# Four-layer transformer decoder with varied attention, cross-attention and expert feed-forward blocks

A Trainium2 kernel in Tile, and a series of changes to it. Each change is traced through the code, then its result is given.

The kernel holds 8192 tokens of width 128 in SBUF as 16 chunks of 512, the tiles `X[c]`, and takes them through a sequence of attention, cross-attention and feed-forward steps that update `X` in place. TensorE does projections, scores, transposes and expert products into PSUM banks from two pools of five and three buffers; VectorE and ScalarE evacuate the banks, and with GpSimd they mask, exponentiate, normalise and add. Most of the larger intermediate tiles come from tagged slots listed in `SPACES`, mostly two per tag, and a new tile waits until the readers of the tile that held its slot are done. `pipelined` and the loop of `mha` write the code of neighbouring chunks interleaved so that engines overlap. The order between engines follows from the recorded reads and writes of each tile; no semaphore is written by hand.

## The inputs

The reference program's inputs, by name, type and shape:

~~~text
x: float32 [128, 64, 128]
ctx_1024: float32 [128, 64, 128]
mask_BxS2_ik0: int32 [128, 64]
mask_Bx1xSxS2_bk0: bool [128, 1, 64, 64]
L0_attn_gate_w: float32 [128, 8]
L0_attn_gate_b: float32 [8]
L0_attn_w1: float32 [8, 128, 512]
L0_attn_b1: float32 [8, 512]
L0_attn_w2: float32 [8, 512, 128]
L0_attn_b2: float32 [8, 128]
L0_xattn_Wq: float32 [128, 128]
L0_xattn_bq: float32 [128]
L0_xattn_Wk: float32 [128, 128]
L0_xattn_bk: float32 [128]
L0_xattn_Wv: float32 [128, 128]
L0_xattn_bv: float32 [128]
L0_ffn_W1: float32 [512, 128]
L0_ffn_b1: float32 [512]
L0_ffn_W2: float32 [128, 512]
L0_ffn_b2: float32 [128]
L1_attn_Wq: float32 [128, 128]
L1_attn_Wk: float32 [128, 128]
L1_attn_Wv: float32 [128, 128]
L1_attn_Wo: float32 [128, 128]
L1_attn_lambda_q1: float32 [8]
L1_attn_lambda_k1: float32 [8]
L1_attn_lambda_q2: float32 [8]
L1_attn_lambda_k2: float32 [8]
L1_xattn_W_q: float32 [128, 128]
L1_xattn_W_k: float32 [128, 128]
L1_xattn_W_v: float32 [128, 128]
L1_xattn_b_v: float32 [128]
L1_xattn_W_o: float32 [128, 128]
L1_xattn_b_o: float32 [128]
L1_ffn_router_w: float32 [32, 128]
L1_ffn_router_b: float32 [32]
L1_ffn_weights1: float32 [32, 128, 32]
L1_ffn_bias1: float32 [32, 32]
L1_ffn_weights2: float32 [32, 32, 128]
L1_ffn_bias2: float32 [32, 128]
L2_attn_Wq: float32 [128, 128]
L2_attn_Wk: float32 [64, 128]
L2_attn_Wv: float32 [64, 128]
L2_attn_Wo: float32 [128, 128]
L2_attn_bo: float32 [128]
L2_xattn_q_w: float32 [128, 128]
L2_xattn_q_b: float32 [128]
L2_xattn_k_w: float32 [128, 128]
L2_xattn_k_b: float32 [128]
L2_xattn_v_w: float32 [128, 128]
L2_xattn_v_b: float32 [128]
L2_ffn_dw_kernel: float32 [128, 1, 3]
L2_ffn_dw_bias: float32 [128]
L2_ffn_pw_w: float32 [128, 128]
L2_ffn_pw_b: float32 [128]
L2_ffn_router_w: float32 [8, 128]
L2_ffn_router_b: float32 [8]
L2_ffn_expert_w: float32 [8, 128, 128]
L2_ffn_expert_b: float32 [8, 128]
L2_ffn_out_w: float32 [128, 128]
L2_ffn_out_b: float32 [128]
L2_ffn_norm_w: float32 [128]
L2_ffn_ff_down_w: float32 [32, 128]
L2_ffn_ff_down_b: float32 [32]
L2_ffn_ff_up_w: float32 [128, 32]
L2_ffn_ff_up_b: float32 [128]
L3_attn_W_qkva: float32 [384, 128]
L3_attn_gamma: float32 [128]
L3_xattn_Wq: float32 [128, 128]
L3_xattn_bq: float32 [128]
L3_xattn_Wk: float32 [128, 128]
L3_xattn_bk: float32 [128]
L3_xattn_Wv: float32 [128, 128]
L3_xattn_bv: float32 [128]
L3_xattn_Wo: float32 [128, 128]
L3_xattn_bo: float32 [128]
L3_ffn_wg: float32 [128, 8]
L3_ffn_W1: float32 [8, 128, 512]
L3_ffn_b1: float32 [8, 512]
L3_ffn_W2: float32 [8, 512, 128]
L3_ffn_b2: float32 [8, 128]
~~~

## The kernel

This version passes the check below. Parts that the changes do not touch are left out, as marked.

~~~python
import math
from contextlib import ExitStack
import numpy as np
import concourse.bass as bass
import concourse.tile as tile
from concourse import mybir
from concourse.masks import make_identity
from concourse._compat import with_exitstack
F32 = mybir.dt.float32
BF16 = mybir.dt.bfloat16
I32 = mybir.dt.int32
U8 = mybir.dt.uint8
AF = mybir.ActivationFunctionType
ALU = mybir.AluOpType
AX = mybir.AxisListType
PSUM = bass.MemoryType.PSUM
DRAM = bass.MemoryType.DRAM
P = 128
B, S, D = 128, 64, 128
NTOK = B * S
TPC = 4
CT = TPC * P
BPC = CT // S
NC = NTOK // CT
H, HD = 16, 8
FF, FK = 512, 4
E8, E32 = 8, 32
CAP = int(NTOK / E8 * 1.25) + 1
RT = 11
RP = -(-CAP // RT)
RCAP = RT * RP
LAMBDA_INIT = 0.8 - 0.6 * math.exp(-0.3 * 1)
LN_EPS = 1e-5
NEG = -1e30
SELBIG = float(2.0**100)
RSQRT_SEED = 1597463007.0
SPACES = {
    "wts": (8 * P, 3), "tab": (1024, 2), "h": (8 * 512, 2), "e": (2048, 2),
    "xT": (512, 2), "r": (512, 3), "qT": (512, 2), "kT": (BPC * (S + 2), 2), "o": (512, 2), "oT": (512, 2),
    "tmp": (512, 2), "t1": (256, 2), "ye": (512, 2),
}
LAYER_WEIGHTS = ["l0x", "l0f", "l1a", "l1x", "l1f", "l2a", "l2x", "l2f", "l3a", "l3x"]
def _rope_tables():
# ... lines 44 to 52 left out
    rows = [np.tile(t.T, (H, 1)) for t in (c * sc, s * sc, c * (1.0 / sc), s * (1.0 / sc))]
    return np.stack(rows, 1).astype(f32)
def _constants():
# ... lines 56 to 62 left out
    rev8 = np.broadcast_to(E8 - np.arange(E8), (P, E8)).astype(f32)
    rev32 = np.broadcast_to(E32 - np.arange(E32), (P, E32)).astype(f32)
    iota8 = np.broadcast_to(np.arange(E8), (P, E8)).astype(f32)
    out["small"] = np.concatenate([hmask, vm2, rev8, rev32, iota8], 1)
    g, r = p // 32, p % 32
    at = r[:, None] + 32 * np.arange(2)[None]
    idh = (at[:, :, None] == k).astype(f32)
    keep = (k < at[:, :, None]) | ((at[:, :, None] == 0) & (k == 0))
    causal = np.where(keep, 0.0, NEG).astype(f32)
    slopes = 2.0 ** -(4 * g[:, None] + np.arange(4)[None] + 1.0)
    dist = np.abs(at[:, :, None] - k)
    alibi = -dist[:, :, None, :] * slopes[:, None, :, None]
    neg = -(r[:, None] % 16 == np.arange(16)[None]).astype(f32)
    one = (r[:, None] == np.arange(32)[None]).astype(f32)
    out["half"] = np.concatenate([idh.reshape(P, -1), causal.reshape(P, -1), alibi.reshape(P, -1).astype(f32), neg, one], 1)
    out["rope"] = _rope_tables()
    rot = np.zeros((P, P), f32)
    rot[np.arange(1, P, 2), np.arange(0, P, 2)] = -1.0
    rot[np.arange(0, P, 2), np.arange(1, P, 2)] = 1.0
    tri = (p[:, None] < p[None]).astype(f32)
    out["sq"] = np.stack([rot, tri, np.ones((P, P), f32)], 1)
    sel = np.zeros((P, 8, P), f32)
    for j in range(8):
        for e in range(4):
            sel[4 * j + e, j, 32 * e : 32 * e + 32] = SELBIG
    out["sel"] = sel
    return out
_SMALL = {}
_o = 0
for _n, _w in (("hmask", 4), ("vm2", 2), ("rev8", 8), ("rev32", 32), ("iota8", 8)):
    _SMALL[_n] = (_o, _o + _w)
    _o += _w
def _square(w):
    return w.reshape(P, -1, P)
def _tall(w):
    return w.reshape(-1, P, P).transpose(1, 0, 2)
_WEIGHTS = {
    "l0x": lambda i: [_square(i[f"L0_xattn_W{n}"]) for n in "qkv"],
    "l0f": lambda i: [_square(i["L0_ffn_W1"].T), _tall(i["L0_ffn_W2"].T)],
    "l1a": lambda i: [_square(i[f"L1_attn_W{n}"].T) for n in "qkvo"] + [_square(i["L1_attn_Wq"]), _square(i["L1_attn_Wk"])],
    "l1x": lambda i: [_square(i[f"L1_xattn_W_{n}"]) for n in "qkvo"],
    "l1f": lambda i: [
        _square(i["L1_ffn_weights1"].transpose(1, 0, 2).reshape(P, E32 * 32)),
        _tall(i["L1_ffn_weights2"].reshape(E32 * 32, D)),
    ],
    "l2a": lambda i: [_square(i["L2_attn_Wq"].T)]
# ... lines 109 to 120 left out
_NBLOCKS = {"l0x": 3, "l0f": 8, "l1a": 6, "l1x": 4, "l1f": 16, "l2a": 4, "l2x": 3, "l2f": 11, "l3a": 3, "l3x": 4}
_COLS = [
# ... lines 123 to 127 left out
    ("l1xbv", 1, lambda i: i["L1_xattn_b_v"][:, None]),
    ("l1fb1", 8, lambda i: i["L1_ffn_bias1"].reshape(8, P).T),
    ("l2xbq", 1, lambda i: i["L2_xattn_q_b"][:, None]),
    ("l2xbk", 1, lambda i: i["L2_xattn_k_b"][:, None]),
# ... lines 132 to 146 left out
_ROWS = [
# ... lines 148 to 161 left out
_ROW_WIDTH = {"gateb": 8, "l1frb": 32, "l2frb": 8, "lam": 32}
# ... lines 163 to 168 left out
_COL_AT, _NCOL = _spans([(n, w) for n, w, _ in _COLS])
_ROW_AT, _NROW = _spans([(n, _ROW_WIDTH.get(n, P)) for n, _ in _ROWS])
# ... lines 171 to 186 left out
def tile_decoder(ctx: ExitStack, tc: tile.TileContext, a, out):
    nc = tc.nc
    const = ctx.enter_context(tc.tile_pool(name="const", bufs=1))
    slots = ctx.enter_context(tc.tile_pool(name="slots", bufs=1))
    space = ctx.enter_context(tc.tile_pool(name="space", bufs=2))
    sm = ctx.enter_context(tc.tile_pool(name="sm", bufs=2))
    psA = ctx.enter_context(tc.tile_pool(name="psA", bufs=5, space=PSUM))
    psB = ctx.enter_context(tc.tile_pool(name="psB", bufs=3, space=PSUM))
    dram = ctx.enter_context(tc.tile_pool(name="dram", bufs=1, space=DRAM))
    mm = nc.tensor.matmul
    V, A, G = nc.vector, nc.scalar, nc.gpsimd
# ... lines 198 to 200 left out
    def resident(name, shape, src, eng=None):
        t = const.tile(shape, F32, tag=name, name=name)
        (eng or nc.sync).dma_start(out=t, in_=src)
        return t
    def work(tag, shape=(P, 512), name=None, dt=F32):
        width, bufs = SPACES[tag]
        t = space.tile([P, width], F32, tag=tag, name=name or tag, bufs=bufs)
        n = math.prod(shape[1:])
        t = t if dt == F32 else t.bitcast(dt)
        t = t[: shape[0], :n]
        if len(shape) > 2:
            ax = "abcd"[: len(shape) - 1]
            t = t.rearrange(f"p ({' '.join(ax)}) -> p {' '.join(ax)}", **dict(zip(ax[1:], shape[2:])))
        return t
    X = [const.tile([P, TPC, D], F32, tag=f"x{c}", name=f"x{c}") for c in range(NC)]
# ... lines 216 to 219 left out
    def slot(n, shape, name):
        return slots.tile(list(shape), F32, tag=f"slot{n}", name=name)
# ... lines 222 to 234 left out
    W = {}
    def load_weights(n):
        if 0 < n < 11:
# ... lines 238 to 243 left out
            W[n] = parts[0] if len(parts) == 1 else parts
    def table(name, shape, src):
        t = work("tab", shape, name)
        nc.sync.dma_start(out=t, in_=src)
        return t
    def col(n):
        return cols[:, _COL_AT[n][0] : _COL_AT[n][1]]
    def row(n):
        return rows[:, _ROW_AT[n][0] : _ROW_AT[n][1]]
    def sc(n):
        return small[:, _SMALL[n][0] : _SMALL[n][1]]
    ident = const.tile([P, P], F32, tag="ident", name="ident")
    make_identity(nc, ident)
    def bank(name):
        return psB.tile([P, 512], F32, tag="m", name=name)
    def wide(name):
        return psA.tile([P, 512], F32, tag="s", name=name)
    def transposed(src, name, bias=None, scale=None, pad=False):
        ps = bank(f"{name}_ps")
        for t in range(TPC):
            nc.tensor.transpose(ps[:, t * P : (t + 1) * P], src[:, t, :], ident)
        dst = work(name)
        if bias is not None:
            A.activation(dst, ps, AF.Identity, bias=bias)
        elif scale is not None:
            A.activation(dst, ps, AF.Identity, scale=scale)
        else:
            A.copy(dst, ps)
        return dst
    def rsqrt(v, n, name):
        y = sm.tile([P, n], F32, tag=f"rsy{n}", name=f"{name}_y")
        u = sm.tile([P, n], F32, tag=f"rsu{n}", name=f"{name}_u")
        b = sm.tile([P, n], I32, tag=f"rsb{n}", name=f"{name}_b")
# ... lines 277 to 283 left out
    def layernorm(c, r, store=False):
        st = sm.tile([P, TPC, 6], F32, tag="lnst", name="lnst")
        mv = sm.tile([P, TPC, 2], F32, tag="lnmv", name="lnmv")
        for t in range(TPC):
            V.bn_stats(st[:, t, :], r[:, t, :])
        for t in range(TPC):
            V.bn_aggr(mv[:, t, :], st[:, t, :])
        v = sm.tile([P, TPC], F32, tag="lnv", name="lnv")
        V.tensor_scalar(v, mv[:, :, 1], LN_EPS, None, ALU.add)
        y = rsqrt(v, TPC, "ln")
        for t in range(TPC):
            G.tensor_scalar(X[c][:, t, :], r[:, t, :], mv[:, t, 0:1], y[:, t : t + 1], ALU.subtract, ALU.mult)
        if store:
            nc.sync.dma_start(out=out_v[c], in_=X[c])
    def with_bias(c, name):
        xb = work("r", (P, TPC, D), "xb")
        G.tensor_tensor(xb, X[c], row(name)[:, None, :].to_broadcast([P, TPC, D]), ALU.add)
        return xb
    def add_norm(c, y, base=None):
        r = work("r", (P, TPC, D)) if base is None else base
        V.tensor_tensor(r, y.rearrange("p (t d) -> p t d", t=TPC), X[c] if base is None else base, ALU.add)
        layernorm(c, r)
    def pipelined(items, first, second):
        state = None
        for i in items:
            new = first(i)
            if state is not None:
                second(*state)
            state = (i, new)
        second(*state)
    def first_of(l, n, revn, shape, name, s=None, oh=None):
        m = sm.tile([*shape, 1], F32, tag=f"fo_m{shape[1]}_{n}", name=f"{name}_m")
        full = [*shape, n]
        V.tensor_reduce(m[:, :, 0], l, AX.X, ALU.max)
        if s is None:
            s = sm.tile(full, F32, tag=f"fo_s{shape[1]}_{n}", name=f"{name}_s")
            oh = sm.tile(full, F32, tag=f"fo_o{shape[1]}_{n}", name=f"{name}_o", bufs=4)
        V.tensor_tensor(s, l, m.to_broadcast(full), ALU.is_equal)
        V.tensor_tensor(s, s, sc(revn)[:, None, :].to_broadcast(full), ALU.mult)
        k = sm.tile([*shape, 1], F32, tag=f"fo_k{shape[1]}_{n}", name=f"{name}_k")
        V.tensor_reduce(k[:, :, 0], s, AX.X, ALU.max)
        V.tensor_tensor(oh, s, k.to_broadcast(full), ALU.is_equal)
        return oh, m
    def logits(srcT, w, n, bias, name, l=None):
        ps = bank(f"{name}_ps")
        for t in range(TPC):
            mm(ps[:, t * n : (t + 1) * n], srcT[:, t * P : (t + 1) * P], w, start=True, stop=True)
        if l is None:
            l = sm.tile([P, TPC, n], F32, tag=f"lg{n}", name=name)
        v = ps[:, : TPC * n].rearrange("p (t e) -> p t e", t=TPC)
        V.tensor_tensor(l, v, bias[:, None, :].to_broadcast([P, TPC, n]), ALU.add)
        return l
    def top2(l, name):
# ... lines 337 to 340 left out
        d = sm.tile([P, TPC, 1], F32, tag="t2d", name=f"{name}_d")
        V.tensor_tensor(d, m1, m2, ALU.subtract)
        p = sm.tile([P, 2, TPC, 1], F32, tag="t2p", name=f"{name}_p")
        A.activation(p[:, 0], d, AF.Sigmoid)
        A.activation(p[:, 1], d, AF.Sigmoid, scale=-1.0)
        w = sm.tile(full, F32, tag="t2w", name=f"{name}_w")
# ... lines 347 to 350 left out
    def moe_top2():
# ... lines 352 to 357 left out
        def begin(c):
# ... lines 359 to 368 left out
            st[c] = (xT, ew, acc)
        def hidden(ce):
            c, e = ce
            if e == 0:
                begin(c)
            xT = st[c][0]
            hT = work("h", (P, FK, 512), "hT")
            for k in range(0, FK, 2):
                ps = [wide("h_ps") for _ in range(2)]
                for j in range(2):
                    mm(ps[j], t1[e][:, (k + j) * P : (k + j + 1) * P], xT, start=True, stop=True)
                for j in range(2):
                    n = e * FK + k + j
                    A.activation(hT[:, k + j, :], ps[j], AF.Gelu_apprx_tanh, bias=col("l0b1")[:, n : n + 1])
            return hT
        def output(ce, hT):
            c, e = ce
            _, ew, acc = st[c]
            y = bank("y")
            for t in range(TPC):
                for k in range(FK):
                    mm(y[:, t * P : (t + 1) * P], hT[:, k, t * P : (t + 1) * P], t2[e][:, k, :], start=(k == 0), stop=(k == FK - 1))
            for t in range(TPC):
                V.scalar_tensor_tensor(acc[:, t, :], y[:, t * P : (t + 1) * P], ew[:, t, e : e + 1], acc[:, t, :], ALU.mult, ALU.add)
            if e == E8 - 1:
                layernorm(c, acc)
        pipelined([(c, e) for c in range(NC) for e in range(E8)], hidden, output)
    CTX = [None] * NC
    def load_context():
        for g in range(0, NC, 8):
# ... lines 399 to 401 left out
            for c in range(8):
# ... lines 403 to 406 left out
                (A.copy if c % 2 else V.tensor_copy)(CTX[g + c], ps)
    def projected(w, srcT, name, bias=None):
        ps = bank(f"{name}_ps")
        mm(ps, w, srcT, start=True, stop=True)
# ... lines 411 to 416 left out
    def xattn_single():
        w = W[1]
        scale = 1.0 / math.sqrt(D)
        def scores(c):
            xT = transposed(X[c], "xT")
            qT = projected(w[:, 0, :], xT, "qT", col("l0xbq"))
            kT = projected(w[:, 1, :], CTX[c], "kT", col("l0xbk"))
            xb = with_bias(c, "l0xbv")
            s = psA.tile([P, TPC, S], F32, tag="s", name="s1_ps")
            for p in range(TPC):
                for j in range(2):
                    b = slice((2 * p + j) * S, (2 * p + j + 1) * S)
                    mm(s[j * S : (j + 1) * S, p, :], qT[:, b], kT[:, b], start=True, stop=True)
            v = bank("v1_ps")
            for f in range(2):
                for j in range(2):
                    for i in range(2):
                        b = 4 * f + 2 * i + j
                        mm(v[i * S : (i + 1) * S, (2 * f + j) * D : (2 * f + j + 1) * D], CTX[c][:, b * S : (b + 1) * S], w[:, 2, :], start=True, stop=True)
            vz = work("e", (P, 4, 2, D), "vz")
            for i in range(2):
                V.tensor_scalar(vz[:, :, i, :], v.rearrange("p (n d) -> p n d", n=4), sc("vm2")[:, i : i + 1], None, ALU.mult)
            m = sm.tile([P, TPC, 1], F32, tag="m1", name="m1")
            V.tensor_reduce(m[:, :, 0], s, AX.X, ALU.max)
            e = work("tmp", (P, TPC, S), "e1")
            V.tensor_tensor(e, s, m.to_broadcast([P, TPC, S]), ALU.subtract)
            A.activation(e, e, AF.Exp, scale=scale)
            den = sm.tile([P, TPC], F32, tag="den1", name="den1")
            V.tensor_reduce(den, e, AX.X, ALU.add)
            V.reciprocal(den, den)
            return e, vz, den, xb
        def values(c, state):
            e, vz, den, xb = state
            ps = bank("p1_ps")
            for f in range(2):
                nc.tensor.transpose(ps[:, f * P : (f + 1) * P], e[:, 2 * f : 2 * f + 2, :].rearrange("p n k -> p (n k)"), ident)
            pT = work("t1", (P, 2, P), "p1T")
            A.copy(pT, ps[:, : 2 * P].rearrange("p (f q) -> p f q", f=2))
            y = bank("y")
            for f in range(2):
                for j in range(2):
                    mm(
                        y[j * S : (j + 1) * S, f * 256 : (f + 1) * 256],
                        pT[:, f, j * S : (j + 1) * S],
                        vz[:, 2 * f + j].rearrange("p i d -> p (i d)"),
                        start=True, stop=True,
                    )
            for t in range(TPC):
                V.scalar_tensor_tensor(xb[:, t, :], y[:, t * P : (t + 1) * P], den[:, t : t + 1], xb[:, t, :], ALU.mult, ALU.add)
            layernorm(c, xb)
        pipelined(range(NC), scores, values)
    def ffn_ternary():
        w = W[2]
        wt = work("tab", (P, 2, FK, P), "tern")
        for n in range(2):
            src = w[:, 4 * n : 4 * n + 4, :].rearrange("p k m -> p (k m)")
            t = work("tmp", (P, 512), "absw")
            s = sm.tile([P, 1], F32, tag="terns", name="terns")
# ... lines 475 to 486 left out
            V.tensor_tensor(df, df, src, ALU.add)
        def hidden(c):
            xT = transposed(X[c], "xT")
            xb = with_bias(c, "l0fb2")
            hT = work("h", (P, FK, 512), "hT")
            for k in range(0, FK, 2):
                ps = [wide("h_ps") for _ in range(2)]
                for j in range(2):
                    mm(ps[j], wt[:, 0, k + j, :], xT, start=True, stop=True)
                for j in range(2):
                    A.activation(hT[:, k + j, :], ps[j], AF.Gelu, bias=col("l0fb1")[:, k + j : k + j + 1])
            return hT, xb
        def output(c, state):
            hT, xb = state
            y = bank("y")
            for t in range(TPC):
                for k in range(FK):
                    mm(y[:, t * P : (t + 1) * P], hT[:, k, t * P : (t + 1) * P], wt[:, 1, k, :], start=(k == 0), stop=(k == FK - 1))
            add_norm(c, y, xb)
        pipelined(range(NC), hidden, output)
    half = const.tile([P, 816], BF16, tag="half", name="half")
# ... lines 508 to 511 left out
    sel = const.tile([P, 16, S], BF16, tag="hsel", name="hsel")
    V.tensor_copy(sel, half[:, 768:784, None].to_broadcast([P, 16, S]))
    identh = const.tile([P, P], BF16, tag="identh", name="identh")
    V.tensor_copy(identh, ident)
    VX = [const.tile([P, BPC * 8 * 34], F32, tag=f"vx{n}", name=f"vx{n}") for n in range(2)]
    def rows32(t, g):
        return t[32 * g : 32 * g + 32]
    def mha(prepare, wv, finish, mask=None, diff=False):
# ... lines 520 to 528 left out
        def expanded(x, n, eb):
            for h in range(4):
# ... lines 531 to 534 left out
                else:
                    (G if h == 2 else V).tensor_scalar(dst, x, mine, None, ALU.mult)
        def load(c):
            st[c] = {}
            st[c]["steps"] = prepare(c, st[c])
        def project(c):
            s = st[c]
            s["eb"] = work("h", (P, 2, 4, 512), "eb")
            for n in range(2):
                x = s["steps"](n)
                s["qk"[n]] = x
                expanded(x, n, s["eb"])
        def project_v(c):
            src, vx = st[c]["src"], vxs[c % 2]
            per = dh * 8
# ... lines 550 to 565 left out
        def scores(c, hf):
            s = st[c]
            if hf == 0:
                s["m"] = sm.tile([P, 4, TPC, 4], F32, tag="m64", name="m64")
            ps = [wide(f"s{g}_ps") for g in range(4)]
            more = mask is not None
            for u in range(2):
                for j in range(2):
                    b = slice((4 * hf + 2 * u + j) * S, (4 * hf + 2 * u + j + 1) * S)
                    for g in range(4):
                        mm(
                            ps[g][j * S : (j + 1) * S, u * 256 : (u + 1) * 256].rearrange("p (h k) -> p h k", h=4),
                            rows32(s["q"], g)[:, b], rows32(s["eb"], g)[:, 1, :, b],
                            start=(u == 0), stop=(u == 1 and not more), skip_group_check=True,
                        )
            if more:
                mask(c, hf, ps, None)
            for g in range(4):
                V.tensor_reduce(
                    s["m"][:, g, 2 * hf : 2 * hf + 2, :].rearrange("p t h -> p (t h)"),
                    ps[g].rearrange("p (n k) -> p n k", k=S), AX.X, ALU.max,
                )
        def maxima(c):
            s = st[c]
            m = s["m"].rearrange("p g t h -> p g (t h)")
            hl = sm.tile([P, 4, 2, 16], BF16, tag="hl", name="hl")
# ... lines 592 to 595 left out
            s["mT"] = sm.tile([P, P], BF16, tag="mT", name="mT")
            A.copy(s["mT"], ps)
        def weights(c, hf):
            s = st[c]
            ps = [wide(f"t{g}_ps") for g in range(4)]
            for u in range(2):
                for j in range(2):
                    b = slice((4 * hf + 2 * u + j) * S, (4 * hf + 2 * u + j + 1) * S)
                    for i in range(2):
                        for g in range(4):
                            mm(
                                ps[g][i * S : (i + 1) * S].rearrange("p (u a j q) -> p u a j q", u=2, a=2, j=2)[:, u, :, j, :],
                                rows32(s["k"], g)[:, b], rows32(s["eb"], g)[:, 0, i::2, b],
                                start=(u == 0 and j == 0), stop=False, skip_group_check=True,
                            )
            if mask is not None:
                mask(c, hf, None, ps)
            for u in range(2):
                for a_ in range(2):
                    for i in range(2):
                        for g in range(4):
                            mm(
                                ps[g][i * S : (i + 1) * S, (2 * u + a_) * P : (2 * u + a_ + 1) * P],
                                rows32(sel, g)[:, 4 * (2 * hf + u) + 2 * a_ + i, :], rows32(s["mT"], g),
                                start=False, stop=(u == 1 and a_ == 1), skip_group_check=True,
                            )
            e = work("e", (P, 4, 512))
# ... lines 623 to 625 left out
        def values(c, hf):
            s = st[c]
            if hf == 0:
                s["o"] = work("o", (P, TPC, D))
                s["tmp"] = work("ye", (P, 2, 8, 2, 16), "dtmp") if diff else None
            e, o, vx = s["e"][hf], s["o"], vxs[c % 2]
            ev = e.rearrange("p g (u a j q) -> p g u a j q", u=2, a=2, j=2)
            n_t = 1 if diff else 2
            for u0 in range(0, 2, n_t):
                ps = bank("av_ps")
                av = ps[:, : n_t * 8 * wide_v].rearrange("p (n w) -> p n w", w=wide_v)
                for u in range(u0, u0 + n_t):
                    for n in range(8):
                        for j in range(2):
                            mm(
                                av[j * S : (j + 1) * S, 8 * (u - u0) + n, :], ev[:, n // 2, u, n % 2, j, :],
                                vx[:, 2 * (2 * hf + u) + j, n, :], start=True, stop=True,
                            )
                rc = sm.tile([P, 8 * n_t, 2], F32, tag=f"rc{n_t}", name="rc")
                V.reciprocal(rc, av[:, :, 2 * dh :])
                src = av[:, :, : 2 * dh].rearrange("p n (i d) -> p n i d", i=2)
                t = 2 * hf + u0
                if diff:
                    V.tensor_scalar(rc[:, :, 1], rc[:, :, 1], nlam, None, ALU.mult)
                    d = s["tmp"][:, u0]
                    V.tensor_tensor(d, src, rc[:, :, :, None].to_broadcast([P, 8, 2, dh]), ALU.mult)
                    G.tensor_tensor(o[:, t, :].rearrange("p (n d) -> p n d", n=8), d[:, :, 0, :], d[:, :, 1, :], ALU.add)
                else:
                    dst = o[:, t : t + 2, :].rearrange("p t (n i d) -> p (t n) i d", n=8, i=2)
                    V.tensor_tensor(dst, src, rc[:, :, :, None].to_broadcast([P, 16, 2, dh]), ALU.mult)
        nlam = lam_neg() if diff else None
        on = range(NC)
        for c in range(-2, NC + 1):
            last = finish(c - 1, st[c - 1]) if c - 1 in on else iter(())
            if c in on:
                weights(c, 0)
            if c + 2 in on:
                load(c + 2)
            if c - 1 in on:
                values(c - 1, 1)
            if c + 1 in on:
                scores(c + 1, 0)
            next(last, None)
            if c + 1 in on:
                project_v(c + 1)
            if c in on:
                weights(c, 1)
                values(c, 0)
            for _ in last:
                pass
            if c + 1 in on:
                scores(c + 1, 1)
            if c + 2 in on:
                project(c + 2)
            if c + 1 in on:
                maxima(c + 1)
            st.pop(c - 1, None)
    def out_projected(c, o, wo, bv=None, base=None):
        oT = transposed(o, "oT", bias=bv)
        yield
        y = bank("y")
        for t in range(TPC):
            mm(y[:, t * P : (t + 1) * P], oT[:, t * P : (t + 1) * P], wo, start=True, stop=True)
        add_norm(c, y, base() if base else None)
    def lam_neg():
        t = sm.tile([P, 2, HD], F32, tag="lamt", name="lamt")
        s = const.tile([P, 2], F32, tag="lams", name="lams")
        l = row("lam").rearrange("p (s n d) -> p s n d", s=2, n=2)
        V.tensor_tensor(t, l[:, 0], l[:, 1], ALU.mult)
        V.tensor_reduce(s, t, AX.X, ALU.add)
        A.activation(s, s, AF.Exp)
        n = const.tile([P, 1], F32, tag="nlam", name="nlam")
# ... lines 698 to 700 left out
    def attn_diff():
        w = W[3]
        ps = bank("rot_ps")
        rot = work("tab", (P, 2, P), "wrot")
        for n in range(2):
            mm(ps[:, n * P : (n + 1) * P], w[:, 4 + n, :], sq[:, 0, :], start=True, stop=True)
        V.tensor_copy(rot, ps[:, : 2 * P].rearrange("p (n m) -> p n m", n=2))
        def rotated(xT, n):
            name = "qk"[n] + "T"
            full = [P, BPC, S]
            t = []
            for k, wk in enumerate((w[:, n, :], rot[:, n, :])):
                ps = bank(f"{name}_ps{k}")
                mm(ps, wk, xT, start=True, stop=True)
                d = work("tmp" if k else name, full, f"{name}{k}")
                V.tensor_tensor(d, ps.rearrange("p (b s) -> p b s", b=BPC), rope[:, 2 * n + k, None, :].to_broadcast(full), ALU.mult)
                t.append(d)
            G.tensor_tensor(t[0], t[0], t[1], ALU.add)
            return t[0].rearrange("p b s -> p (b s)")
        def prepare(c, s):
            xT = s["src"] = transposed(X[c], "xT")
            return lambda n: rotated(xT, n)
        def finish(c, s_):
            o = s_["o"]
            s = work("tmp", (P, TPC, D), "sq")
            V.tensor_tensor(s, o, o, ALU.mult)
            ms = sm.tile([P, TPC * 8], F32, tag="ms32", name="ms32")
            V.tensor_reduce(ms, s.rearrange("p t (h d) -> p (t h) d", h=8), AX.X, ALU.add)
            V.tensor_scalar(ms, ms, 1.0 / 16, 1e-5, ALU.mult, ALU.add)
            y = rsqrt(ms, TPC * 8, "rms")
            V.tensor_scalar(y, y, 1.0 - LAMBDA_INIT, None, ALU.mult)
            ov = o.rearrange("p t (h d) -> p (t h) d", h=8)
            V.tensor_tensor(ov, ov, y[:, :, None].to_broadcast([P, TPC * 8, 16]), ALU.mult)
            yield from out_projected(c, o, w[:, 3, :])
        mha(prepare, w[:, 2, :], finish, diff=True)
    def cross(w, bq, bk):
        def prepare(c, s):
            xT = transposed(X[c], "xT")
            s["src"] = CTX[c]
            return lambda n: (
                projected(w[:, 1, :], CTX[c], "kT", None if bk is None else col(bk)) if n
                else projected(w[:, 0, :], xT, "qT", None if bq is None else col(bq))
            )
        return prepare
    def everywhere(keys, other=False):
        def add(c, hf, s, t):
            for h in range(2):
                rows = idh[:, h, :]
                for x in range(2):
                    for g in range(4):
                        q = slice(x * S, (x + 1) * S)
                        if s:
                            k = rows32(keys, g)[:, h]
                            if not other:
                                mm(s[g][q], rows32(rows, g), k.to_broadcast([32, 8, S]), start=False, stop=(h == 1), skip_group_check=True)
                            else:
                                for u in range(2):
                                    mm(s[g][q, u * 256 : (u + 1) * 256], rows32(rows, g), k.rearrange("p h k -> p (h k)"), start=False, stop=(h == 1), skip_group_check=True)
                        elif not other:
                            mm(t[g][q], rows32(keys, g)[:, h, 0, :], rows32(rows, g)[:, None, :].to_broadcast([32, 8, S]), start=False, stop=False, skip_group_check=True)
                        else:
                            for u in range(2):
                                k = rows32(keys, g)[:, h, x::2, None, :].to_broadcast([32, 2, 2, S])
                                mm(t[g][q, u * 256 : (u + 1) * 256], rows32(rows, g), k, start=False, stop=False, skip_group_check=True)
        return add
    def xattn_causal():
        w = W[4]
        mha(
            cross(w, None, None), w[:, 2, :],
            lambda c, s: out_projected(c, s["o"], w[:, 3, :], bv=col("l1xbv"), base=lambda: with_bias(c, "l1xbo")),
            mask=everywhere(half[:, 128:256].rearrange("p (n h k) -> p n h k", n=2, h=1)),
        )
    def attn_alibi():
        w = W[6]
        def prepare(c, s):
            xT = s["src"] = transposed(X[c], "xT")
            return lambda n: projected(w[:, n, :], xT, "qk"[n] + "T")
        mha(
            prepare, w[:, 2, :],
            lambda c, s: out_projected(c, s["o"], w[:, 3, :], base=lambda: with_bias(c, "l2abo")),
            mask=everywhere(half[:, 256:768].rearrange("p (n h k) -> p n h k", n=2, h=4), other=True),
        )
    def xattn_padded():
        pi = work("tab", (P, 4, S), "padi", I32)
        for g in range(4):
            nc.sync.dma_start(out=pi[32 * g : 32 * g + 32], in_=a["kpad"].rearrange("(n r) k -> r n k", n=4))
        pad = sm.tile([P, 4, S], BF16, tag="padb", name="padb", bufs=1)
        V.tensor_scalar(pad, pi, 0.0, NEG, ALU.is_gt, ALU.mult)
        one = work("tab", (P, 32, S // 2), "oneb").bitcast(BF16).rearrange("p a b -> p (a b)").rearrange("p (r k) -> p r k", r=32)
        V.tensor_copy(one, half[:, 784:816, None].to_broadcast([P, 32, S]))
        def mask(c, hf, s, t):
            for u in range(2):
                for j in range(2):
                    b = BPC * c + 4 * hf + 2 * u + j
                    if s:
                        for g in range(4):
                            mm(
                                s[g][j * S : (j + 1) * S, u * 256 : (u + 1) * 256],
                                rows32(one, g)[:, b % 32, :], rows32(pad, g)[:, b // 32, None, :].to_broadcast([32, 4, S]),
                                start=False, stop=(u == 1), skip_group_check=True,
                            )
                        continue
                    for i in range(2):
                        for g in range(4):
                            mm(
                                t[g][i * S : (i + 1) * S].rearrange("p (u a j q) -> p u a j q", u=2, a=2, j=2)[:, u, :, j, :],
                                rows32(pad, g)[:, b // 32, :], rows32(one, g)[:, b % 32, None, :].to_broadcast([32, 2, S]),
                                start=False, stop=False, skip_group_check=True,
                            )
        def finish(c, s):
            r = with_bias(c, "l2xbv")
            G.tensor_tensor(r, s["o"], r, ALU.add)
            yield
            layernorm(c, r)
        mha(cross(W[7], "l2xbq", "l2xbk"), W[7][:, 2, :], finish, mask=mask)
    def xattn_masked():
        w = W[10]
        rows_of = a["amask"].rearrange("(c b n r) k -> c r b n k", b=BPC, n=2, r=32)
        store = {}
        begin = cross(w, "l3xbq", "l3xbk")
        def prepare(c, s):
            m = work("t1", (P, BPC, 2, S // 4), "mu").bitcast(U8).rearrange("p b n k -> p (b n k)").rearrange("p (b n k) -> p b n k", b=BPC, n=2)
            for g in range(4):
                nc.sync.dma_start(out=m[32 * g : 32 * g + 32], in_=rows_of[c])
            then = begin(c, s)
            def step(n):
                if n == 0:
# ... lines 828 to 832 left out
        def mask(c, hf, s, t):
            f = store[c]
            for h in range(2):
                for u in range(2):
                    for j in range(2):
                        b = 4 * hf + 2 * u + j
                        if s:
                            for g in range(4):
                                mm(
                                    s[g][j * S : (j + 1) * S, u * 256 : (u + 1) * 256],
                                    rows32(idh, g)[:, h, :], rows32(f, g)[:, b, h, None, :].to_broadcast([32, 4, S]),
                                    start=False, stop=(h == 1 and u == 1), skip_group_check=True,
                                )
                            continue
                        for i in range(2):
                            for g in range(4):
                                mm(
                                    t[g][i * S : (i + 1) * S].rearrange("p (u a j q) -> p u a j q", u=2, a=2, j=2)[:, u, :, j, :],
                                    rows32(f, g)[:, b, h, :], rows32(idh, g)[:, h, None, :].to_broadcast([32, 2, S]),
                                    start=False, stop=False, skip_group_check=True,
                                )
        mha(
            prepare, w[:, 2, :],
            lambda c, s: out_projected(c, s["o"], w[:, 3, :], bv=col("l3xbv"), base=lambda: with_bias(c, "l3xbo")),
            mask=mask,
        )
    def ffn_routed():
        w = W[5]
        sel = table("sel", (P, 8, P), a["c_sel"])
        oh2 = work("tab", (P, 2, TPC, P), "oh2")
        b2 = const.tile([P, D], F32, tag="l1fb2", name="l1fb2")
        G.memset(b2, 0.0)
        nc.sync.dma_start(out=b2[:E32, :], in_=a["l1b2"])
        G.memset(oh2, 0.0)
        def hidden(c):
            xT = transposed(X[c], "xT")
            full = (P, TPC, E32)
            l = logits(xT, col("l1fr"), E32, row("l1frb"), "lg32", work("t1", full, "lg32"))
            oh, _ = first_of(l, E32, "rev32", [P, TPC], "rt", work("tmp", full, "rt_s"), work("o", full, "rt_o"))
            o = oh2[:, c % 2]
            V.tensor_copy(o[:, :, :E32], oh)
            ps = bank("oh_ps")
            for t in range(TPC):
                nc.tensor.transpose(ps[:, t * P : (t + 1) * P], o[:, t, :], ident)
            ohT = work("qT", name="ohT")
            A.copy(ohT, ps)
            ohm = work("kT", name="ohm")
            G.tensor_scalar(ohm, ohT, -1.0, None, ALU.add)
            hT = work("h", (P, 8, 512), "hT8")
            for k in range(0, 8, 2):
                ps = [wide("h_ps") for _ in range(2)]
                for j in range(2):
                    mm(ps[j], w[0][:, k + j, :], xT, start=True, stop=False)
                    mm(ps[j], sel[:, k + j, :], ohm, start=False, stop=True)
                for j in range(2):
                    A.activation(hT[:, k + j, :], ps[j], AF.Relu, bias=col("l1fb1")[:, k + j : k + j + 1])
            return hT, ohT
        def output(c, state):
            hT, ohT = state
            y = bank("y")
            for t in range(TPC):
                q = slice(t * P, (t + 1) * P)
                for k in range(8):
                    mm(y[:, q], hT[:, k, q], w[1][:, k, :], start=(k == 0), stop=False)
                mm(y[:, q], ohT[:, q], b2, start=False, stop=True)
            r = work("r", (P, TPC, D))
            rf = r.rearrange("p t d -> p (t d)")
            V.scalar_tensor_tensor(rf, y, 0.0, X[c].rearrange("p t d -> p (t d)"), ALU.max, ALU.add)
            layernorm(c, r)
        pipelined(range(NC), hidden, output)
    def ffn_conv():
        w = W[8]
        st = {}
        def begin(c):
            ps = bank("xT_ps")
            for t in range(TPC):
                nc.tensor.transpose(ps[:, t * P : (t + 1) * P], X[c][:, t, :], ident)
            xp = work("kT", (P, BPC, S + 2), "xp")
            G.memset(xp[:, :, 0:2], 0.0)
            A.copy(xp[:, :, 2:], ps.rearrange("p (b s) -> p b s", b=BPC))
            xc = work("qT", (P, BPC, S), "xc")
            V.tensor_scalar(xc, xp[:, :, 0:S], col("dw")[:, 0:1], col("dwb"), ALU.mult, ALU.add)
            for k in (1, 2):
                V.scalar_tensor_tensor(xc, xp[:, :, k : k + S], col("dw")[:, k : k + 1], xc, ALU.mult, ALU.add)
            ps = bank("pw_ps")
            mm(ps, w[0][:, 0, :], xc.rearrange("p b s -> p (b s)"), start=True, stop=True)
            s = work("oT", name="pw")
            A.activation(s, ps, AF.Silu, bias=col("pwb"))
            x1T = work("xT", (P, BPC, S), "x1T")
            G.tensor_tensor(x1T, xp[:, :, 2:], s.rearrange("p (b s) -> p b s", b=BPC), ALU.add)
            x1T = x1T.rearrange("p b s -> p (b s)")
            ps = bank("pwT_ps")
            for t in range(TPC):
                nc.tensor.transpose(ps[:, t * P : (t + 1) * P], s[:, t * P : (t + 1) * P], ident)
            acc = work("o", (P, TPC, D), "acc")
            V.tensor_tensor(acc, ps.rearrange("p (t d) -> p t d", t=TPC), with_bias(c, "outb"), ALU.add)
            rw = top2(logits(x1T, col("l2fr"), E8, row("l2frb"), "lg"), "t2")
            st[c] = (x1T, acc, rw)
        def expert(ce):
            c, e = ce
            if e == 0:
                begin(c)
            ps = wide("ye_ps")
            mm(ps, w[(1 + e) // 8][:, (1 + e) % 8, :], st[c][0], start=True, stop=True)
            ye = work("ye")
            A.activation(ye, ps, AF.Silu, bias=col("l2fbe")[:, e : e + 1])
            return ye
        def combine(ce, ye):
            c, e = ce
            _, acc, rw = st[c]
            z = bank("z")
            for t in range(TPC):
# ... lines 945 to 950 left out
        def end(c):
            acc = st.pop(c)[1]
            s = work("tmp", (P, TPC, D), "sq")
            A.activation(s, acc, AF.Square)
            ms = sm.tile([P, TPC], F32, tag="ms4", name="ms4")
# ... lines 956 to 973 left out
    def attn_scan():
        w = W[9]
        def first(c):
            s = work("tmp", (P, TPC, D), "sq")
            A.activation(s, X[c], AF.Square)
            ss = sm.tile([P, TPC], F32, tag="ms4", name="ms4")
# ... lines 980 to 1006 left out
    NT = NTOK // P
    NROWS = E8 * RCAP
    buf = dram.tile([NROWS, D], F32, tag="buf", name="buf")
    yf = dram.tile([NROWS, D], F32, tag="yf", name="yf")
    zero = const.tile([P, 1, RP], F32, tag="zero", name="zero")
# ... lines 1012 to 1015 left out
    def ffn_switch():
        t1, t2 = load_experts("l3", nc.sync)
        b2 = table("l3b2", (P, E8 * D), a["l3b2"].to_broadcast([P, E8 * D]))
        LG = work("o", (P, NT, E8), "LG")
# ... lines 1020 to 1026 left out
        def tmp(name, dt=F32):
            return sm.tile([P, NT], dt, tag=f"sw_{name}", name=f"sw_{name}", bufs=1)
# ... lines 1029 to 1068 left out
        GROUPS = [(0, 4), (4, 4), (8, 3)]
        st = {}
        def begin(e):
            eb = work("e", (RP, RT, D), "eb")
            nc.sync.dma_start(out=eb, in_=buf[e * RCAP : (e + 1) * RCAP, :].rearrange("(p i) d -> p i d", p=RP))
            st[e] = eb
        def hidden(eg):
            e, g = eg
            if g == 0:
                begin(e)
            eb = st[e]
            i0, n = GROUPS[g]
            ps = bank("ebT_ps")
            for i in range(n):
                nc.tensor.transpose(ps[:, i * RP : (i + 1) * RP], eb[:, i0 + i, :], ident[:RP, :RP])
            ebT = work("xT")
            V.tensor_copy(ebT[:, : n * RP], ps[:, : n * RP])
            hT = work("h", (P, FK, 512), "hT")
            for k in range(0, FK, 2):
                ps = [wide("h_ps") for _ in range(2)]
                for j in range(2):
                    mm(ps[j][:, : n * RP], t1[e][:, (k + j) * P : (k + j + 1) * P], ebT[:, : n * RP], start=True, stop=True)
                for j in range(2):
                    b = e * FK + k + j
                    A.activation(hT[:, k + j, : n * RP], ps[j][:, : n * RP], AF.Gelu, bias=col("l3b1")[:, b : b + 1])
            return hT
        def output(eg, hT):
            e, g = eg
            i0, n = GROUPS[g]
            y = bank("y")
            for i in range(n):
                for k in range(FK):
                    mm(y[:RP, i * P : (i + 1) * P], hT[:, k, i * RP : (i + 1) * RP], t2[e][:, k, :], start=(k == 0), stop=(k == FK - 1))
            yo = work("r", (RP, n, D), "yo")
            bias = b2[:RP, None, e * D : (e + 1) * D].to_broadcast([RP, n, D])
            V.tensor_tensor(yo, y[:RP, : n * P].rearrange("p (i d) -> p i d", i=n), bias, ALU.add)
            rows_e = yf[e * RCAP : (e + 1) * RCAP, :].rearrange("(p i) d -> p i d", p=RP)
            nc.sync.dma_start(out=rows_e[:, i0 : i0 + n, :], in_=yo)
# ... lines 1107 to 1127 left out
def kernel(**inputs):
# ... lines 1129 to 1132 left out
    aps = {
        n[3:-5]: nc.dram_tensor(n, v.shape, mybir.dt.from_np(v.dtype), kind="ExternalInput").ap() for n, v in arrays.items()
    }
    out = nc.dram_tensor("out_0_dram", (NTOK, D), F32, kind="ExternalOutput").ap()
# ... lines 1137 to 1141 left out
~~~

## The check

Each version is built for the chip and then run in the instruction-level simulator with its race detector on. The run must end, and the outputs must be finite and agree with the reference within bounds. A version can fail by a data race (a PSUM bank conflict among them), a semaphore race, a deadlock, NaN or inf, wrong values, a read of memory that it has not written, or a refusal by the build. The simulator fills memory that was never written with NaN and refuses most reads of bytes that still belong to an earlier tile. Tile gives a tile its slot at its first write; tiles of one tag take their slots in the order in which the code first writes them, while other ready work may be reordered; a deadlock over slots is found when the kernel is built.

## Change 1, to the kernel above

~~~diff
--- before.py
+++ after.py
@@ -894,7 +894,7 @@
                 q = slice(t * P, (t + 1) * P)
                 for k in range(8):
                     mm(y[:, q], hT[:, k, q], w[1][:, k, :], start=(k == 0), stop=False)
-                mm(y[:, q], ohT[:, q], b2, start=False, stop=True)
+                mm(y[:, q], rows32(ohT, t)[:, q], rows32(b2, t), start=False, stop=True)
             r = work("r", (P, TPC, D))
             rf = r.rearrange("p t d -> p (t d)")
             V.scalar_tensor_tensor(rf, y, 0.0, X[c].rearrange("p t d -> p (t d)"), ALU.max, ALU.add)
~~~

The closing bias matmul of `output` in `ffn_routed` now takes 32-row group `t` of `ohT` and of `b2` for token tile `t`, instead of all 128 rows. Two things are to be checked: whether rows `32t` to `32t+31` of `ohT` hold the one-hot for every `t`, and whether the same rows of `b2` hold the expert biases from `l1b2`.

`G.memset(oh2, 0.0)` clears every column and `V.tensor_copy(o[:, :, :E32], oh)` fills only columns 0 to 31. After the transposes, the one-hot stands in rows 0 to 31 of `ohT` for all four `t`, and rows 32 to 127 are zero. `b2` is likewise zero outside `b2[:E32, :]`. Both places hold only for `t = 0`: tiles 1 to 3 would lose their bias, a fault that shows when outputs are compared.

The run stops before that, in the bank. `y` is 512 F32 columns, 2048 bytes, one bank, and every `y[:, q]` covers its 128 partitions. The bias matmul of `t = 0` has stationary rows 0 to 31, that of `t = 1` rows 32 to 63. The Trainium skill (PSUM — Partial Sum Buffer) says different row tiles cannot access one bank at the same time and leaves the synchronization to software. In `scores` each `rows32(..., g)` has its own `ps[g]`. Here the matmuls follow each other on `nc.tensor`, and none waits for the first bias write: a race in chunk 0.

Verdict: it fails with a data race.

Result: the version failed with a data race.

~~~text
PsumBankConflict: PSUM bank conflict (core 0): PE WRITE(y_22151) and the earlier PE WRITE(y_22151) both use PSUM bank 6, partitions 0-31, and nothing orders them: the earlier instruction is PE instruction #16005 and engine PE is only synchronized with PE instructions through #15988. PSUM collision: two Tensor Engine matmuls from different row tiles (stationary operands at SBUF partitions 0 and 32, tiling mode 32x128) write the same PSUM bank quadrant (partitions 0-127 and 0-127) without ordering. The PE array runs different row tiles of one tiling mode concurrently; on trn2 this is NRT error 1004 (PSUM_COLLISION) at 4 or more fp32 columns per matmul and silently wrong sums at 1-2 columns. Order the two with a semaphore wait, or put them on different banks. (neuron-cc's scheduler fences such pairs, in a pass concourse does not run; Tile serializes the accesses to each PSUM bank.)
[cut]
~~~

## Change 2, to the kernel above

~~~diff
--- before.py
+++ after.py
@@ -654,32 +654,35 @@
                     dst = o[:, t : t + 2, :].rearrange("p t (n i d) -> p (t n) i d", n=8, i=2)
                     V.tensor_tensor(dst, src, rc[:, :, :, None].to_broadcast([P, 16, 2, dh]), ALU.mult)
         nlam = lam_neg() if diff else None
-        on = range(NC)
         for c in range(-2, NC + 1):
-            last = finish(c - 1, st[c - 1]) if c - 1 in on else iter(())
+            on = range(NC)
+            last = finish(c - 1, st[c - 1]) if c - 1 in on else None
+            if c + 1 in on:
+                scores(c + 1, 0)
+            if c + 2 in on:
+                load(c + 2)
+            if last:
+                values(c - 1, 1)
             if c in on:
                 weights(c, 0)
             if c + 2 in on:
-                load(c + 2)
-            if c - 1 in on:
-                values(c - 1, 1)
+                project(c + 2)
             if c + 1 in on:
-                scores(c + 1, 0)
-            next(last, None)
-            if c + 1 in on:
-                project_v(c + 1)
+                scores(c + 1, 1)
+            if last:
+                next(last)
+            if c in on:
+                values(c, 0)
+            if last:
+                for _ in last:
+                    pass
+                del st[c - 1]
             if c in on:
                 weights(c, 1)
-                values(c, 0)
-            for _ in last:
-                pass
-            if c + 1 in on:
-                scores(c + 1, 1)
             if c + 2 in on:
-                project(c + 2)
+                project_v(c + 2)
             if c + 1 in on:
                 maxima(c + 1)
-            st.pop(c - 1, None)
     def out_projected(c, o, wo, bv=None, base=None):
         oT = transposed(o, "oT", bias=bv)
         yield
@@ -808,8 +811,8 @@
                                 start=False, stop=False, skip_group_check=True,
                             )
         def finish(c, s):
-            r = with_bias(c, "l2xbv")
-            G.tensor_tensor(r, s["o"], r, ALU.add)
+            r = work("r", (P, TPC, D))
+            G.tensor_tensor(r, s["o"], with_bias(c, "l2xbv"), ALU.add)
             yield
             layernorm(c, r)
         mha(cross(W[7], "l2xbq", "l2xbk"), W[7][:, 2, :], finish, mask=mask)
~~~

The steps in the loop of `mha` are reordered, with `project_v` moved one chunk earlier, and `finish` in `xattn_padded` writes its sum to its own `r` tile. Two things are to be checked: whether `vxs[c % 2]` still holds chunk `c` until `values(c, 1)` has read it, and whether two slots of `h` and `kT` suffice with `project(c + 2)` before `weights(c, 1)`.

`project_v(c)` takes `vxs[c % 2]` and `values(c, hf)` reads `vxs[c % 2]`, so chunks `c` and `c + 2` share one entry. `VX` holds two `const` tiles, which get no new slot per chunk; a read returns what the last write before it in the code put there. Trip `c = 0` issues `values(0, 0)`, `weights(0, 1)` and then `project_v(2)`, which overwrites `vxs[0]`. `values(0, 1)` follows only in trip `c = 1`, as `values(c - 1, 1)`. It multiplies the attention weights of chunk 0 by the values of chunk 2.

`project(c + 2)` writes `eb` in `h` and the keys in `kT`, in the slots of chunk `c`, which `weights(c, 1)` reads later in the code. Apart from constants and masks, that call reads tiles of chunk `c`, and nothing that `project(c + 2)` makes. It can run first while the new writes wait, so two slots suffice.

`NC` is 16, so `project_v(c + 2)` runs for `c` up to 13. The second halves of chunks 0 to 13 are computed from another chunk's values, in an ordered and finite way, but wrongly.

Verdict: it gives wrong values.

Result: the version gave wrong values.

~~~text
output 0 (128, 64, 128): relative error 5.018e-01 (under 2e-2 is asked for); farthest at (71, 35, 59): 1.6449763774871826 for -3.053818702697754
~~~

## Change 3, to the kernel above

~~~diff
--- before.py
+++ after.py
@@ -858,7 +858,10 @@
         )
     def ffn_routed():
         w = W[5]
-        sel = table("sel", (P, 8, P), a["c_sel"])
+        sel = work("tab", (P, 8, P), "selh", BF16)
+        self32 = work("e", (P, 8, P), "sel32")
+        nc.sync.dma_start(out=self32, in_=a["c_sel"])
+        V.tensor_copy(sel, self32)
         oh2 = work("tab", (P, 2, TPC, P), "oh2")
         b2 = const.tile([P, D], F32, tag="l1fb2", name="l1fb2")
         G.memset(b2, 0.0)
@@ -876,7 +879,7 @@
                 nc.tensor.transpose(ps[:, t * P : (t + 1) * P], o[:, t, :], ident)
             ohT = work("qT", name="ohT")
             A.copy(ohT, ps)
-            ohm = work("kT", name="ohm")
+            ohm = work("kT", name="ohm", dt=BF16)
             G.tensor_scalar(ohm, ohT, -1.0, None, ALU.add)
             hT = work("h", (P, 8, 512), "hT8")
             for k in range(0, 8, 2):
~~~

In `ffn_routed`, `sel` becomes a BF16 tile cast from an F32 staging tile `self32` in tag `e`, and `ohm` is written as BF16. Two things are to be checked: whether `SELBIG` and the values of `ohm` are exact in BF16, so that selected experts receive exactly zero, and whether the slots of `tab` and `e` serve `sel`, `oh2` and `self32` until their last reads.

`SELBIG` is 2 to the power 100, a power of two, which BF16 holds exactly; the other entries of `sel` are 0. `ohT` is a transposed one-hot, 0 or 1, so `ohm` is -1 or 0, also exact. For a selected expert the product is `SELBIG` times 0, and nothing is added to `ps[j]`. For any other it is minus 2 to the power 100, which `AF.Relu` turns into 0. Rows 32 to 127 of `ohm` are -1, but those rows of `sel` are 0. Both operands of this matmul are BF16, and the sum stays F32 in PSUM.

Tag `tab` has two slots of 1024 F32 columns. `sel` needs 1024 BF16 elements and `oh2` 2 x 4 x 128 F32 elements; no third `tab` tile is made in `ffn_routed`, so both live until the last chunk. `self32` takes 1024 of the 2048 columns of an `e` slot. Its one reader, `V.tensor_copy(sel, self32)`, depends on the DMA that fills it, and the cast precedes every mask matmul.

Verdict: it passes the check.

Result: the version passed the check.

## Change 4, on top of change 3

~~~diff
--- before.py
+++ after.py
@@ -81,10 +81,11 @@
     rot[np.arange(0, P, 2), np.arange(1, P, 2)] = 1.0
     tri = (p[:, None] < p[None]).astype(f32)
     out["sq"] = np.stack([rot, tri, np.ones((P, P), f32)], 1)
-    sel = np.zeros((P, 8, P), f32)
-    for j in range(8):
-        for e in range(4):
-            sel[4 * j + e, j, 32 * e : 32 * e + 32] = SELBIG
+    sel = np.zeros((P, 2, P), f32)
+    for n in range(2):
+        for j in range(4):
+            for x in range(4):
+                sel[32 * j + 4 * (4 * n + j) + x, n, 32 * x : 32 * x + 32] = SELBIG
     out["sel"] = sel
     return out
 _SMALL = {}
@@ -858,51 +859,66 @@
         )
     def ffn_routed():
         w = W[5]
-        sel = work("tab", (P, 8, P), "selh", BF16)
-        self32 = work("e", (P, 8, P), "sel32")
+        sel = work("tab", (P, 2, P), "selh", BF16)
+        self32 = work("tmp", (P, 2, P), "sel32")
         nc.sync.dma_start(out=self32, in_=a["c_sel"])
         V.tensor_copy(sel, self32)
-        oh2 = work("tab", (P, 2, TPC, P), "oh2")
-        b2 = const.tile([P, D], F32, tag="l1fb2", name="l1fb2")
-        G.memset(b2, 0.0)
-        nc.sync.dma_start(out=b2[:E32, :], in_=a["l1b2"])
-        G.memset(oh2, 0.0)
-        def hidden(c):
+        b2 = work("tab", (P, D), "l1fb2")
+        for g in range(4):
+            nc.sync.dma_start(out=rows32(b2, g), in_=a["l1b2"])
+        st = {}
+        def choose(c):
             xT = transposed(X[c], "xT")
             full = (P, TPC, E32)
             l = logits(xT, col("l1fr"), E32, row("l1frb"), "lg32", work("t1", full, "lg32"))
             oh, _ = first_of(l, E32, "rev32", [P, TPC], "rt", work("tmp", full, "rt_s"), work("o", full, "rt_o"))
-            o = oh2[:, c % 2]
-            V.tensor_copy(o[:, :, :E32], oh)
+            o = work("oT", (P, TPC, 4, E32), "oh4")
+            V.tensor_copy(o, oh[:, :, None, :].to_broadcast([P, TPC, 4, E32]))
+            st[c] = xT, o
+        def spread(c):
+            xT, o = st[c]
             ps = bank("oh_ps")
             for t in range(TPC):
-                nc.tensor.transpose(ps[:, t * P : (t + 1) * P], o[:, t, :], ident)
+                nc.tensor.transpose(ps[:, t * P : (t + 1) * P], o[:, t].rearrange("p g e -> p (g e)"), ident)
             ohT = work("qT", name="ohT")
             A.copy(ohT, ps)
             ohm = work("kT", name="ohm", dt=BF16)
-            G.tensor_scalar(ohm, ohT, -1.0, None, ALU.add)
+            V.tensor_scalar(ohm, ps, -1.0, None, ALU.add)
+            st[c] = xT, ohT, ohm
+        def hidden(c):
+            xT, _, ohm = st[c]
             hT = work("h", (P, 8, 512), "hT8")
-            for k in range(0, 8, 2):
-                ps = [wide("h_ps") for _ in range(2)]
-                for j in range(2):
-                    mm(ps[j], w[0][:, k + j, :], xT, start=True, stop=False)
-                    mm(ps[j], sel[:, k + j, :], ohm, start=False, stop=True)
-                for j in range(2):
-                    A.activation(hT[:, k + j, :], ps[j], AF.Relu, bias=col("l1fb1")[:, k + j : k + j + 1])
-            return hT, ohT
-        def output(c, state):
-            hT, ohT = state
+            for n in range(2):
+                ps = [wide("h_ps") for _ in range(4)]
+                for j in range(4):
+                    mm(ps[j], w[0][:, 4 * n + j, :], xT, start=True, stop=False)
+                for j in range(4):
+                    mm(ps[j], rows32(sel, j)[:, n, :], rows32(ohm, j), start=False, stop=True)
+                for j in range(4):
+                    k = 4 * n + j
+                    A.activation(hT[:, k, :], ps[j], AF.Relu, bias=col("l1fb1")[:, k : k + 1])
+            return hT
+        def output(c, hT):
+            ohT = st.pop(c)[1]
             y = bank("y")
             for t in range(TPC):
                 q = slice(t * P, (t + 1) * P)
                 for k in range(8):
                     mm(y[:, q], hT[:, k, q], w[1][:, k, :], start=(k == 0), stop=False)
-                mm(y[:, q], ohT[:, q], b2, start=False, stop=True)
+                mm(y[:, q], rows32(ohT, t)[:, q], rows32(b2, t), start=False, stop=True)
             r = work("r", (P, TPC, D))
             rf = r.rearrange("p t d -> p (t d)")
             V.scalar_tensor_tensor(rf, y, 0.0, X[c].rearrange("p t d -> p (t d)"), ALU.max, ALU.add)
             layernorm(c, r)
-        pipelined(range(NC), hidden, output)
+        choose(0)
+        spread(0)
+        for c in range(NC):
+            if c + 1 < NC:
+                choose(c + 1)
+            hT = hidden(c)
+            if c + 1 < NC:
+                spread(c + 1)
+            output(c, hT)
     def ffn_conv():
         w = W[8]
         st = {}
~~~

`ffn_routed` replicates the one-hot and `b2` over four 32-row groups, runs the mask and bias matmuls per group, and splits its pipeline into `choose`, `spread`, `hidden` and `output`. Two things are to be checked: whether the bias matmuls from four row groups into the one bank `y` never overlap another row group's write, and whether `sel`'s rows match `ohm`'s expert order in each group.

`y = bank("y")` is 512 F32 columns, 2048 bytes, exactly one bank, and each `y[:, q]` covers all 128 partitions of it. The bias matmul of tile `t` takes its stationary operand from `rows32(ohT, t)`: rows 0 to 31 for `t = 0`, rows 32 to 63 for `t = 1`. These are two row tiles of the array. The Trainium skill (PSUM — Partial Sum Buffer) states that different row tiles cannot access one bank at the same time and that software must synchronize them. Between the two stand eight 128-row matmuls on `nc.tensor`, and none waits for the completion of the first bias write. The mask matmuls differ: group `j` writes only `ps[j]`, its own bank.

`o` repeats `oh` four times, so row `32 * j + e` of `ohm` is expert `e`. In group `j`, `sel` sets row `4 * (4 * n + j) + x` for columns `32 * x`, and block `4 * n + j` holds expert `4 * (4 * n + j) + x` there. That order matches. The writes into `y` at `t = 0` and `t = 1` of the first chunk remain a race.

Verdict: it fails with a data race.

Result: the version failed with a data race.

~~~text
PsumBankConflict: PSUM bank conflict (core 0): PE WRITE(y_22122) and the earlier PE WRITE(y_22122) both use PSUM bank 5, partitions 0-31, and nothing orders them: the earlier instruction is PE instruction #15997 and engine PE is only synchronized with PE instructions through #15984. PSUM collision: two Tensor Engine matmuls from different row tiles (stationary operands at SBUF partitions 0 and 32, tiling mode 32x128) write the same PSUM bank quadrant (partitions 0-127 and 0-127) without ordering. The PE array runs different row tiles of one tiling mode concurrently; on trn2 this is NRT error 1004 (PSUM_COLLISION) at 4 or more fp32 columns per matmul and silently wrong sums at 1-2 columns. Order the two with a semaphore wait, or put them on different banks. (neuron-cc's scheduler fences such pairs, in a pass concourse does not run; Tile serializes the accesses to each PSUM bank.)
[cut]
~~~

## Change 5, on top of change 3

~~~diff
--- before.py
+++ after.py
@@ -81,10 +81,11 @@
     rot[np.arange(0, P, 2), np.arange(1, P, 2)] = 1.0
     tri = (p[:, None] < p[None]).astype(f32)
     out["sq"] = np.stack([rot, tri, np.ones((P, P), f32)], 1)
-    sel = np.zeros((P, 8, P), f32)
-    for j in range(8):
-        for e in range(4):
-            sel[4 * j + e, j, 32 * e : 32 * e + 32] = SELBIG
+    sel = np.zeros((P, 2, P), f32)
+    for n in range(2):
+        for j in range(4):
+            for x in range(4):
+                sel[32 * j + 4 * (4 * n + j) + x, n, 32 * x : 32 * x + 32] = SELBIG
     out["sel"] = sel
     return out
 _SMALL = {}
@@ -858,51 +859,66 @@
         )
     def ffn_routed():
         w = W[5]
-        sel = work("tab", (P, 8, P), "selh", BF16)
-        self32 = work("e", (P, 8, P), "sel32")
+        sel = work("tab", (P, 2, P), "selh", BF16)
+        self32 = work("tmp", (P, 2, P), "sel32")
         nc.sync.dma_start(out=self32, in_=a["c_sel"])
         V.tensor_copy(sel, self32)
-        oh2 = work("tab", (P, 2, TPC, P), "oh2")
-        b2 = const.tile([P, D], F32, tag="l1fb2", name="l1fb2")
-        G.memset(b2, 0.0)
-        nc.sync.dma_start(out=b2[:E32, :], in_=a["l1b2"])
-        G.memset(oh2, 0.0)
-        def hidden(c):
+        b2 = work("tab", (P, D), "l1fb2")
+        for g in range(4):
+            nc.sync.dma_start(out=rows32(b2, g), in_=a["l1b2"])
+        st = {}
+        def choose(c):
             xT = transposed(X[c], "xT")
             full = (P, TPC, E32)
             l = logits(xT, col("l1fr"), E32, row("l1frb"), "lg32", work("t1", full, "lg32"))
             oh, _ = first_of(l, E32, "rev32", [P, TPC], "rt", work("tmp", full, "rt_s"), work("o", full, "rt_o"))
-            o = oh2[:, c % 2]
-            V.tensor_copy(o[:, :, :E32], oh)
+            o = work("oT", (P, TPC, 4, E32), "oh4")
+            V.tensor_copy(o, oh[:, :, None, :].to_broadcast([P, TPC, 4, E32]))
+            st[c] = xT, o
+        def spread(c):
+            xT, o = st[c]
             ps = bank("oh_ps")
             for t in range(TPC):
-                nc.tensor.transpose(ps[:, t * P : (t + 1) * P], o[:, t, :], ident)
+                nc.tensor.transpose(ps[:, t * P : (t + 1) * P], o[:, t].rearrange("p g e -> p (g e)"), ident)
             ohT = work("qT", name="ohT")
             A.copy(ohT, ps)
             ohm = work("kT", name="ohm", dt=BF16)
-            G.tensor_scalar(ohm, ohT, -1.0, None, ALU.add)
+            V.tensor_scalar(ohm, ps, -1.0, None, ALU.add)
+            st[c] = xT, ohT, ohm
+        def hidden(c):
+            xT, _, ohm = st[c]
             hT = work("h", (P, 8, 512), "hT8")
-            for k in range(0, 8, 2):
-                ps = [wide("h_ps") for _ in range(2)]
-                for j in range(2):
-                    mm(ps[j], w[0][:, k + j, :], xT, start=True, stop=False)
-                    mm(ps[j], sel[:, k + j, :], ohm, start=False, stop=True)
-                for j in range(2):
-                    A.activation(hT[:, k + j, :], ps[j], AF.Relu, bias=col("l1fb1")[:, k + j : k + j + 1])
-            return hT, ohT
-        def output(c, state):
-            hT, ohT = state
+            for n in range(2):
+                ps = [wide("h_ps") for _ in range(4)]
+                for j in range(4):
+                    mm(ps[j], w[0][:, 4 * n + j, :], xT, start=True, stop=False)
+                for j in range(4):
+                    mm(ps[j], rows32(sel, j)[:, n, :], rows32(ohm, j), start=False, stop=True)
+                for j in range(4):
+                    k = 4 * n + j
+                    A.activation(hT[:, k, :], ps[j], AF.Relu, bias=col("l1fb1")[:, k : k + 1])
+            return hT
+        def output(c, hT):
+            ohT = st.pop(c)[1]
             y = bank("y")
             for t in range(TPC):
                 q = slice(t * P, (t + 1) * P)
                 for k in range(8):
                     mm(y[:, q], hT[:, k, q], w[1][:, k, :], start=(k == 0), stop=False)
-                mm(y[:, q], ohT[:, q], b2, start=False, stop=True)
+                mm(y[:, q], ohT[:E32, q], b2[:E32], start=False, stop=True)
             r = work("r", (P, TPC, D))
             rf = r.rearrange("p t d -> p (t d)")
             V.scalar_tensor_tensor(rf, y, 0.0, X[c].rearrange("p t d -> p (t d)"), ALU.max, ALU.add)
             layernorm(c, r)
-        pipelined(range(NC), hidden, output)
+        choose(0)
+        spread(0)
+        for c in range(NC):
+            if c + 1 < NC:
+                choose(c + 1)
+            hT = hidden(c)
+            if c + 1 < NC:
+                spread(c + 1)
+            output(c, hT)
     def ffn_conv():
         w = W[8]
         st = {}
~~~

`ffn_routed` replicates the one-hot over four 32-row groups for the mask matmuls, takes the bias from the first `E32` rows, and splits its pipeline into `choose`, `spread`, `hidden` and `output`. Two things are to be checked: whether `sel`'s rows match `ohm`'s expert order in each group, and whether two slots of `xT`, `qT` and `kT` suffice with `spread(c + 1)` before `output(c)`.

`o` has shape `(P, TPC, 4, E32)` with `oh` repeated over the third axis, so the transposes put expert `e` on rows `32 * g + e` for each `g`. `sel` sets row `32 * j + 4 * (4 * n + j) + x`, columns `32 * x` to `32 * x + 31`. Within group `j` that row is expert `4k + x` with `k = 4 * n + j`, the expert whose 32 columns stand there in block `k`. Group `j` writes only `ps[j]`, so the four row groups use four banks; the bias always uses rows 0 to 31, one row tile.

When `spread(c + 1)` is written, `ohT` of `c + 1` takes the `qT` slot of `c - 1`, last read in `output(c - 1)`, one trip earlier. The `ohm` and `xT` of `c - 1` were last read in `hidden(c - 1)`, also one trip earlier, so two slots each serve. `hidden` asks for four of the five `psA` buffers per round; the second round waits for readers that stand earlier in the code, such as the `AF.Relu` reads of the first, which need nothing later.

Verdict: it passes the check.

Result: the version passed the check.

## Change 6, on top of change 5

~~~diff
--- before.py
+++ after.py
@@ -864,8 +864,7 @@
         nc.sync.dma_start(out=self32, in_=a["c_sel"])
         V.tensor_copy(sel, self32)
         b2 = work("tab", (P, D), "l1fb2")
-        for g in range(4):
-            nc.sync.dma_start(out=rows32(b2, g), in_=a["l1b2"])
+        nc.sync.dma_start(out=b2[:E32], in_=a["l1b2"])
         st = {}
         def choose(c):
             xT = transposed(X[c], "xT")
~~~

The four DMAs that copied `l1b2` into each 32-row group of `b2` become one DMA into the first `E32` rows. Two things are to be checked: whether every read of `b2` stays within the rows that this DMA writes, and whether the `ohT` rows paired with them in `output` hold the one-hot in the expert order of `l1b2`.

`nc.sync.dma_start(out=b2[:E32], in_=a["l1b2"])` writes partitions 0 to 31 of the `tab` tile, all 128 columns of the view. The only reader of `b2` in `ffn_routed` is the last matmul of each token tile, with `b2[:E32]` as its moving operand. It reads 32 partitions and 128 columns, exactly the bytes of the DMA, and depends on it. Partitions 32 to 127 of the slot keep whatever an earlier tile left, but no instruction reads them through `b2`.

`o` has shape `(P, TPC, 4, E32)`, and its rearrangement to `p (g e)` puts group 0 in columns 0 to 31. After the transposes, row `e` of `ohT[:E32]` says for each token whether expert `e` was taken. The DMA puts row `e` of `l1b2` on partition `e`. The product over 32 rows therefore picks the row of the chosen expert for every token, and all four values of `t` use the same rows of both operands. The dropped copies fed no instruction, so `y` receives the same terms.

Verdict: it passes the check.

Result: the version passed the check.
